# A change to a kernel

A Trainium2 kernel in raw Bass. Each change is traced through the code before it is run; then its result is given, and at the end why.

## The inputs

The reference program's inputs, by name, type and shape:

~~~text
L0_attn_x: float32 [4, 1024, 128]
L0_attn_Wqkv_w: float32 [384, 128]
L0_attn_Wqkv_b: float32 [384]
L0_attn_gn_w: float32 [128]
L0_attn_gn_b: float32 [128]
L0_attn_out_w: float32 [128, 128]
L0_attn_out_b: float32 [128]
L0_ffn_router_w: float32 [16, 128]
L0_ffn_bias: float32 [16]
L0_ffn_gate_w: float32 [16, 128, 128]
L0_ffn_up_w: float32 [16, 128, 128]
L0_ffn_down_w: float32 [16, 128, 128]
L0_ffn_sh_gate_w: float32 [128, 256]
L0_ffn_sh_up_w: float32 [128, 256]
L0_ffn_sh_down_w: float32 [256, 128]
~~~

## The kernel

This version passes the check below. Parts that the changes do not touch are left out, as marked.

~~~python
from contextlib import ExitStack
import concourse.bass as bass
from concourse import mybir
F32 = mybir.dt.float32
F32R = mybir.dt.float32r
ALU = mybir.AluOpType
ACT = mybir.ActivationFunctionType
AX = mybir.AxisListType
P = 128
HEAD = 4
EPS = 1e-5
GROUPS, PER_GROUP = 4, 4
# ... lines 13 to 16 left out
TILES = BLOCK // P
NEAR_ZERO = 2.0 ** -24
TAKEN = -2.0 ** 126
FIRSTS = (3.0e38, 2.5e38, 2.0e38, 1.5e38)
def macaron_kernel(nc, x, Wqkv_w, Wqkv_b, gn_w, gn_b, out_w, out_b, router_w, bias,
                   gate_w, up_w, down_w, sh_gate_w, sh_up_w, sh_down_w, out):
    BATCH, SEQ, D = x.shape
    E = router_w.shape[0]
    UNITS = SHARED + E
    PAIR = 2 * UNITS
    BT = SEQ // P
# ... lines 28 to 31 left out
    ATT0, ATT1 = 2, BATCH + 2
# ... lines 33 to 43 left out
    SQUARE = 32
    ATT_OPS = 18
    ATT_ACT = 9
    ATT_PE = 8
    GROUP_OPS = 6
    assert D == P and BT * P == SEQ and NBLK == 2 * BATCH and E == GROUPS * PER_GROUP
    x_v = x.rearrange("b (p j) d -> b p j d", j=BT)
    out_v = out.rearrange("b (p h j) d -> b h p j d", h=2, j=TILES)
    ctx = ExitStack()
    with ctx:
        def sb(name, shape, dt=F32):
            return ctx.enter_context(nc.sbuf_tensor(name, shape, dt))
        def pb(name):
            return ctx.enter_context(nc.psum_tensor(name, [P, 512], F32))
        def sem(name):
            return ctx.enter_context(nc.semaphore(name))
        X = sb("X", [P, BATCH * BT, P])
        W_in = sb("W_in", [P, UNITS, 3, P])
        W_hi = sb("W_hi", [P, UNITS, 3, P], F32R)
        W_lo = sb("W_lo", [P, UNITS, 3, P], F32R)
        XT = sb("XT", [P, BLOCK])
        XT_hi = sb("XT_hi", [P, 2, BLOCK], F32R)
        XT_lo = sb("XT_lo", [P, 2, BLOCK], F32R)
        S = sb("S", [P, 2, BLOCK])
# ... lines 68 to 72 left out
        YT = sb("YT", [P, BLOCK])
# ... lines 74 to 83 left out
        XN = sb("XN", [P, TILES, P])
# ... lines 85 to 100 left out
        ones = sb("ones", [P, P])
        ident = sb("ident", [P, P])
        warm = sb("warm", [P, 1])
        half = sb("half", [P, BT])
        before = sb("before", [P, TILES, GROUPS, GROUPS])
        blk1 = sb("blk1", [P, P])
        R_in = sb("R_in", [E, P])
        RT = sb("RT", [P, E])
# ... lines 109 to 114 left out
        WkT = sb("WkT", [P, P])
        WvT = sb("WvT", [P, P])
        WoT = sb("WoT", [P, P])
        bk = sb("bk", [P, 1])
        bvb = sb("bvb", [P, P])
        bob = sb("bob", [P, P])
        gw = sb("gw", [P, 1])
        gb = sb("gb", [P, 1])
        ast = sb("ast", [P, BT, 6])
        adiff = sb("adiff", [P, BT])
        asq = sb("asq", [P, BT])
        anmean = sb("anmean", [P, BT])
# ... lines 127 to 136 stand in the diff
        Gn = sb("Gn", [P, P])
        Gc = sb("Gc", [P, P + 1])
        Mf = sb("Mf", [P, P])
        Mm = sb("Mm", [P, P])
        AT = sb("AT", [P, P + 1])
        Am = sb("Am", [P, P])
        columns = sb("columns", [P, 2, SQUARE])
        across = sb("across", [P, SQUARE])
        head_sums = sb("head_sums", [P, SQUARE // HEAD])
        dev = sb("dev", [P, 1])
        gvar = sb("gvar", [P, 1])
        dmean = sb("dmean", [P, 1])
        grstd = sb("grstd", [P, 1])
        gsc1 = sb("gsc1", [P, 1])
        zb = sb("zb", [P, P])
        ATs = sb("ATs", [P, P])
# ... lines 153 to 158 stand in the diff
        gateP = [pb("gateP0"), pb("gateP1")]
        upP = [pb("upP0"), pb("upP1")]
        yP = pb("yP")
        prepP = pb("prepP")
        backP = pb("backP")
        attP = pb("attP")
        combT = nc.dram_tensor("combT", [STEPS, E, BLOCK], F32, kind="Internal").ap()
        x_rows = nc.dram_tensor("x_rows", [STEPS, BLOCK, P], F32, kind="Internal").ap()
        y_rows = nc.dram_tensor("y_rows", [STEPS, BLOCK, P], F32, kind="Internal").ap()
        xa_rows = nc.dram_tensor("xa_rows", [BATCH, SEQ, P], F32, kind="Internal").ap()
        x_first, x_rest = sem("x_first"), sem("x_rest")
        w_in = [sem(f"w_in{i}") for i in range(1 + E // ESEM)]
        router_in, small_in = sem("router_in"), sem("small_in")
        ebias_in, x_second, x_third = sem("ebias_in"), sem("x_second"), sem("x_third")
        const_seq = sem("const_seq")
        w_hi_done, w_lo_done = sem("w_hi_done"), sem("w_lo_done")
        setup_psum, setup_sb = sem("setup_psum"), sem("setup_sb")
        gate_done, up_done, down_done = sem("gate_done"), sem("up_done"), sem("down_done")
        silu_done, mul_done = sem("silu_done"), sem("mul_done")
        gate_weighted = sem("gate_weighted")
        high_done, low_done = sem("high_done"), sem("low_done")
        y_copied, y_turned, x_updated = sem("y_copied"), sem("y_turned"), sem("x_updated")
        y_stored, y_in, rows_stored, rows_in = sem("y_stored"), sem("y_in"), sem("rows_stored"), sem("rows_in")
        stats_seq, rstd_ready, xn_ready = sem("stats_seq"), sem("rstd_ready"), sem("xn_ready")
        xt_done, xt_hi_ready, xt_lo_ready = sem("xt_done"), sem("xt_hi_ready"), sem("xt_lo_ready")
        xt_ready = sem("xt_ready")
        logits_done, silu_route, route_seq = sem("logits_done"), sem("silu_route"), sem("route_seq")
        router_split, logits_turned, logits_summed = sem("router_split"), sem("logits_turned"), sem("logits_summed")
        norm_seq = sem("norm_seq")
        row_added = sem("row_added")
        ct_done, ct_ready, ct_stored = sem("ct_done"), sem("ct_ready"), sem("ct_stored")
        spread_done = sem("spread_done")
        cb_in = [sem(f"cb_in{i}") for i in range(E // CSEM)]
        stored = sem("stored")
        up_half, mul_half, high_half, low_half = sem("up_half"), sem("mul_half"), sem("high_half"), sem("low_half")
        y_half, y_back_half, x_half = sem("y_half"), sem("y_back_half"), sem("x_half")
        att_seq = sem("att_seq")
# ... lines 196 to 202 stand in the diff
        first_turned, first_copied, first_high = sem("first_turned"), sem("first_copied"), sem("first_high")
        down_in, down_hi_done, down_lo_done = sem("down_in"), sem("down_hi_done"), sem("down_lo_done")
        spread_square = sem("spread_square")
        block = ctx.enter_context(nc.Block())
        first_up = (upP[0], upP[1], attP, yP, upP[0], upP[1])
        first_weights = (backP, prepP, backP, attP)
        HALVES = (slice(0, BLOCK // 2), slice(BLOCK // 2, BLOCK))
        def unit_at(step, w):
# ... lines 211 to 221 left out
        def _(sp):
            sp.dma_start(X[:, 0:TILES, :], x_v[0][:, 0:TILES, :]).then_inc(x_first, 16)
            sp.dma_start(R_in[:, :], router_w).then_inc(router_in, 16)
            sp.dma_start(ebias[:, :], bias.unsqueeze(0).broadcast_to([P, E])).then_inc(ebias_in, 16)
            sp.dma_start(X[:, TILES:BT, :], x_v[0][:, TILES:BT, :]).then_inc(x_second, 16)
            for i, w in enumerate((sh_gate_w, sh_up_w)):
                sp.dma_start(W_in[:, 0:SHARED, i, :],
                             w.rearrange("d (s f) -> d s f", s=SHARED)).then_inc(w_in[0], 16)
            for g in range(E // ESEM):
                if g == 1:
                    sp.dma_start(W_in[:, 0:SHARED, 2, :],
                                 sh_down_w.rearrange("(s f) d -> f s d", s=SHARED)).then_inc(down_in, 16)
                for i, w in enumerate((gate_w, up_w, down_w)):
                    sp.dma_start(W_in[:, SHARED + g * ESEM:SHARED + (g + 1) * ESEM, i, :],
                                 w[g * ESEM:(g + 1) * ESEM].rearrange("e k m -> k e m")
                                 ).then_inc(w_in[1 + g], 16)
            sp.dma_start(X[:, BT:2 * BT, :], x_v[1]).then_inc(x_third, 16)
            small = ((Wq[:, 0:P], Wqkv_w[0:P]),
# ... lines 240 to 246 left out
                        (bvb[:, :], Wqkv_b[2 * P:3 * P].unsqueeze(0).broadcast_to([P, P])),
                        (bob[:, :], out_b.unsqueeze(0).broadcast_to([P, P])))
            def spread_weights(t):
                sp.wait_ge(ct_ready, t + 1)
                if t < 2:
                    sp.dma_start(combT[t].rearrange("e (j p) -> (e j) p", p=P),
                                 CT).then_inc(ct_stored, 16)
                else:
                    squares = combT[t].rearrange("e (j a c) -> a (e j) c", j=TILES, c=SQUARE)
                    for a in range(P // SQUARE):
                        sp.dma_start(squares[a].rearrange("(m r) c -> r m c", r=SQUARE),
                                     CTB[a * SQUARE:(a + 1) * SQUARE, :].rearrange("r (m c) -> r m c", c=SQUARE)
                                     ).then_inc(ct_stored, 16)
            def load_weights(t):
                sp.wait_ge(ct_stored, weights_stored(t))
                for g in range(SPREAD // CSEM if t == 0 else 0, E // CSEM):
                    if t > 0:
                        sp.wait_ge(gate_weighted, E * (t - 1) + (g + 1) * CSEM)
                    src = combT[t:t + 1, g * CSEM:(g + 1) * CSEM, :]
                    sp.dma_start(CB[:, g * CSEM:(g + 1) * CSEM, :],
                                 src.broadcast_to([P, CSEM, BLOCK])).then_inc(cb_in[g], 16)
            def turn_output(t):
                sp.wait_ge(y_turned, t + 1)
                squares = y_rows[t].rearrange("(m c) (b r) -> b c m r", c=SQUARE, r=SQUARE)
                for b in range(P // SQUARE):
                    sp.dma_start(squares[b], YB[b * SQUARE:(b + 1) * SQUARE, :]
                                 .rearrange("c (m r) -> c m r", r=SQUARE)).then_inc(y_stored, 16)
                sp.wait_ge(y_stored, 64 * (t + 1))
                if t > 0:
                    sp.wait_ge(x_updated, t)
                sp.dma_start(YP[:, :, :], y_rows[t].rearrange("(j p) d -> p j d", p=P)).then_inc(y_in, 16)
            def store_rows(t):
                sp.wait_ge(xn_ready, 2 * (t + 1))
                sp.dma_start(x_rows[t].rearrange("(j p) d -> p j d", p=P),
                             XN[:, :, :]).then_inc(rows_stored, 16)
            def load_squares(t):
                sp.wait_ge(rows_stored, 16 * (t - 2))
                sp.wait_ge(xt_ready, t)
                squares = x_rows[t].rearrange("(m c) (b r) -> b c m r", c=SQUARE, r=SQUARE)
                for b in range(P // SQUARE):
# ... lines 287 to 295 stand in the diff
                    sp.wait_ge(w_lo_done, UNITS)
                else:
                    sp.wait_ge(xat_ready, 2 * b)
                squares = xa_rows[b].rearrange("(m c) (b r) -> b c m r", c=SQUARE, r=SQUARE)
                for i in range(P // SQUARE):
                    sp.dma_start(XAB[i * SQUARE:(i + 1) * SQUARE, :].rearrange("c (m r) -> c m r", r=SQUARE),
                                 squares[i]).then_inc(xa_in, 16)
            def store(t):
                sp.wait_ge(x_updated, t + 1)
                blk = t - NBLK
                sp.dma_start(out_v[blk // 2, blk % 2],
                             X[:, blk * TILES:(blk + 1) * TILES, :]).then_inc(stored, 16)
            spread_weights(0)
            load_weights(0)
            for b in range(2, BATCH):
                sp.dma_start(X[:, b * BT:(b + 1) * BT, :], x_v[b]).then_inc(x_rest, 16)
            for dst, src in small:
                sp.dma_start(dst, src).then_inc(small_in, 16)
            spread_weights(1)
            load_weights(1)
            for t in range(1, STEPS):
                turn_output(t - 1)
                attention = t % 2 == 0 and ATT0 <= t // 2 < ATT1
                if attention:
                    store_attention_rows(t // 2 - ATT0)
# ... lines 321 to 324 left out
                if attention:
                    load_attention_squares(t // 2 - ATT0)
# ... lines 327 to 331 left out
            for h in range(2):
                sp.wait_ge(x_half, h + 1)
                tiles = slice(h * TILES // 2, (h + 1) * TILES // 2)
                sp.dma_start(out_v[BATCH - 1, 1][:, tiles, :],
                             X[:, (NBLK - 1) * TILES:NBLK * TILES, :][:, tiles, :]).then_inc(stored, 16)
            sp.wait_ge(stored, 16 * (NBLK + 1))
        @block.gpsimd
        def _(pool):
            def split_low(unit):
                pool.wait_ge(w_hi_done, unit + 1)
                pool.tensor_tensor(W_lo[:, unit, :, :], W_in[:, unit, :, :],
                                   W_hi[:, unit, :, :].bitcast(F32),
                                   ALU.subtract).then_inc(w_lo_done, 1)
            def split_activations(n, slot):
                pool.wait_ge(high_done, n + 1)
                pool.tensor_tensor(A_lo[:, slot, :], A[:, slot, :], A_hi[:, slot, :].bitcast(F32),
                                   ALU.subtract).then_inc(low_done, 1)
# ... lines 349 to 358 left out
            def residual(t, blk):
                pool.wait_ge(y_in, 16 * (t + 1))
                xb = X[:, blk * TILES:(blk + 1) * TILES, :]
                pool.tensor_tensor(xb, xb, YP[:, :, :], ALU.add).then_inc(x_updated, 1)
            def next_low(t, q):
                pool.wait_ge(xt_hi_ready, t + 1)
                pool.tensor_tensor(XT_lo[:, q, :], XT[:, :], XT_hi[:, q, :].bitcast(F32),
                                   ALU.subtract).then_inc(xt_lo_ready, 1)
            pool.memset(ident[:, :], 0.0).then_inc(const_seq, 1)
            pool.memset(half[:, :], -0.5).then_inc(const_seq, 1)
            pool.memset(ones[:, :], 1.0).then_inc(const_seq, 1)
# ... lines 370 to 374 left out
            pool.memset(Gc[:, :], 0.0).then_inc(const_seq, 1)
# ... lines 376 to 389 left out
            def pair(p, first, attention, last):
                n = PAIR * p
                for u in range(PAIR):
                    w, s = u % UNITS, u // UNITS
                    early = first and s == 0
                    if early and u == 0:
                        pool.wait_ge(down_hi_done, 1)
                        pool.tensor_tensor(W_lo[:, 0:SHARED, 2, :], W_in[:, 0:SHARED, 2, :],
                                           W_hi[:, 0:SHARED, 2, :].bitcast(F32),
                                           ALU.subtract).then_inc(down_lo_done, 1)
                    if early and u in SPLIT_AT:
                        split_low(SPLIT_AT[u])
                    if first and u == 13:
# ... lines 403 to 410 stand in the diff
                        residual(2 * p + s - 1, 2 * ((p - 1 + s) % BATCH) + (1 - s))
                    if w == 0 and not early and not (last and s == 1):
                        next_low(2 * p + s + 1, (s + 1) % 2)
                    if attention and u == 5:
                        pool.wait_ge(att_seq, ATT_OPS * (p - ATT0) + 6)
                        pool.tensor_tensor(arstd[:, :], avar[:, :], half[:, :],
                                           ALU.pow).then_inc(att_pow, 1)
# ... lines 418 to 423 stand in the diff
                                           ALU.pow).then_inc(att_pow, 1)
                    if not (first and u == 0):
                        split_activations(n + u - 1, (u - 1) % SLOTS)
                    if attention and u in (33, 34):
                        g = u - 33
                        if g == 0:
                            pool.wait_ge(att_seq, ATT_OPS * (p - ATT0 + 1))
                        xb = X[:, bass.ds((p - ATT0) * BT + g * TILES, TILES), :]
                        pool.tensor_tensor(xb, xb, brow[:, :].unsqueeze(1).broadcast_to([P, TILES, P]),
                                           ALU.add).then_inc(row_added, 1)
            pool.wait_ge(w_hi_done, SHARED)
            pool.tensor_tensor(W_lo[:, 0:SHARED, 0:2, :], W_in[:, 0:SHARED, 0:2, :],
                               W_hi[:, 0:SHARED, 0:2, :].bitcast(F32), ALU.subtract).then_inc(w_lo_done, SHARED)
# ... lines 437 to 441 left out
            for p in range(1, ATT0):
                pair(p, False, False, False)
            for p in range(ATT0, ATT1):
# ... lines 445 to 449 left out
        def _(pe):
# ... lines 451 to 467 left out
            def transpose_next(t):
# ... lines 469 to 471 left out
                for j in range(TILES):
                    mm = pe.transpose(prepP[:, j * P:(j + 1) * P], XN[:, j, :], ident[:, :])
                mm.then_inc(xt_done, 1)
            def transpose_first():
                for h, bank in enumerate((prepP, upP[1])):
                    pe.wait_ge(xn_ready, h + 1)
                    for j in range(TILES // 2):
                        mm = pe.transpose(bank[:, j * P:(j + 1) * P], XN[:, h * TILES // 2 + j, :], ident[:, :])
                    if h == 0:
                        mm.then_inc(first_turned, 1)
                    else:
                        mm.then_inc(xt_done, 1)
            def logits(t):
                if t < 2:
# ... lines 486 to 490 left out
                    for j in range(TILES):
                        if t == 0 and j == TILES // 2:
                            pe.wait_ge(xt_ready, 1)
                        mm = pe.matmul(backP[:, j * E:(j + 1) * E], XT[:, j * P:(j + 1) * P], RT[:, :],
                                       start=True, stop=True)
                    mm.then_inc(logits_done, 1)
# ... lines 497 to 502 left out
                b = (t - 1) // 2 - ATT0
                if t % 2 and 0 < b <= BATCH:
                    pe.wait_ge(attended, 2 * b)
                router = RT4[:, :, :, :].rearrange("p a e i -> p (a e i)")
                pe.wait_ge(xt_hi_ready, t + 1)
                pe.matmul(backP[:, :], router, XT_hi[:, t % 2, :], start=True, stop=False)
                pe.wait_ge(xt_lo_ready, t + 1)
                pe.matmul(backP[:, :], router, XT_lo[:, t % 2, :], start=False, stop=True).then_inc(logits_done, 1)
            def transpose_weights(t):
                pe.wait_ge(route_seq, ROUTE_OPS * (t + 1))
                if isinstance(t, int) and t == 0:
                    pe.wait_ge(mul_done, 1)
# ... lines 515 to 535 stand in the diff
                    pe.matmul(attP[:, 2 * P:3 * P], Wq[:, 0:P], Mm[:, :],
                              start=True, stop=True).then_inc(att_pe, 1)
                if u == 21:
                    pe.wait_ge(att_act, ATT_ACT * b + 5)
                    pe.matmul(attP[:, 0:P + 1], Am[:, :], Gc[:, :], start=True, stop=True).then_inc(att_pe, 1)
                if u == 30:
                    pe.wait_ge(att_act, ATT_ACT * b + 8)
                    pe.matmul(attP[:, 0:P], ATs[:, :], WoT[:, :], start=True, stop=True)
                    pe.matmul(attP[:, P:2 * P], zb[:, :], WoT[:, :], start=True, stop=True).then_inc(att_pe, 1)
                if u == 33:
                    pe.wait_ge(att_act, ATT_ACT * b + 9)
                    for g, bank in enumerate((attP, backP)):
                        pe.wait_ge(xat_ready, 2 * b + 1 + g)
                        if g == 0:
                            pe.wait_ge(att_seq, v + 18)
                        for j in range(TILES):
                            mm = pe.matmul(bank[:, j * P:(j + 1) * P], XAT[:, g * TILES + j, :], Bm[:, :],
                                           start=True, stop=True)
                        mm.then_inc(att_pe, 1)
            def spread(e):
                for j in range(TILES):
                    c = e * TILES + j
                    mm = pe.transpose(first_weights[e][:, j * P:(j + 1) * P],
                                      comb[:, c:c + 1].broadcast_to([P, P]), ident[:, :])
                mm.then_inc(spread_done, 1)
            def keep_busy(count):
                for _ in range(count):
                    pe.matmul(yP[:, 0:P], ones[:, :], ones[:, :], start=True, stop=True)
# ... lines 564 to 604 left out
            def pair(p, first, attention, last):
                n, t0 = PAIR * p, 2 * p
                if first:
                    first_units()
                for u in range(6 if first else 0, PAIR + (LAG if last else 0)):
                    w, s = u % UNITS, u // UNITS
                    if u < PAIR:
                        if first and u < UNITS:
# ... lines 613 to 616 left out
                        for i, (dst, done, left) in enumerate(((gateP[u % 2], gate_done, left),
                                                               (upP[u % 2], up_done, (mul_done, n + u - 1)))):
                            if first and u == 6 and i == 0:
# ... lines 620 to 634 left out
                    if first and u == 20:
                        pe.wait_ge(small_in, 16 * 10)
                        pe.wait_ge(ct_ready, 2)
                        for i, matrix in enumerate((Wk_in, Wv_in, Wo_in)):
                            mm = pe.transpose(attP[:, i * P:(i + 1) * P], matrix[:, :], ident[:, :])
                        mm.then_inc(setup_psum, 1)
                    early = first and s == 0
                    if not (last and s >= 1):
                        if w == (7 if early else 1):
                            logits(t0 + s + 1)
                    if early and w == 17:
                        transpose_next(2)
                    if attention:
                        attention_stage(u, p - ATT0)
# ... lines 649 to 657 left out
            for p in range(1, ATT0):
                pair(p, False, False, False)
            for p in range(ATT0, ATT1):
# ... lines 661 to 664 left out
            for h, bank in enumerate((backP, prepP)):
                pe.wait_ge(y_half, h + 1)
                for j in range(h * TILES // 2, (h + 1) * TILES // 2):
                    mm = pe.transpose(bank[:, j * P:(j + 1) * P], YT[:, j * P:(j + 1) * P], ident[:, :])
                mm.then_inc(y_back_half, 1)
        @block.scalar
        def _(act):
            def split_high(unit):
                if unit >= SHARED and (unit - SHARED) % ESEM == 0:
                    act.wait_ge(w_in[1 + (unit - SHARED) // ESEM], 48)
                act.copy(W_hi[:, unit, :, :], W_in[:, unit, :, :]).then_inc(w_hi_done, 1)
            def split_shared_high():
                act.wait_ge(w_in[0], 32)
                act.copy(W_hi[:, 0:SHARED, 0:2, :], W_in[:, 0:SHARED, 0:2, :]).then_inc(w_hi_done, SHARED)
            def split_down_high():
                act.wait_ge(down_in, 16)
                act.copy(W_hi[:, 0:SHARED, 2, :], W_in[:, 0:SHARED, 2, :]).then_inc(down_hi_done, 1)
            def copy_y(t):
                act.wait_ge(down_done, UNITS * (t + 1))
                if isinstance(t, int) and t == STEPS - 1:
                    act.wait_ge(y_turned, t)
                    for h in range(2):
                        cols = HALVES[h]
                        act.copy(YT[:, cols], yP[:, cols]).then_inc(y_half, 1)
# ... lines 689 to 691 left out
                act.activation(YT[:, :], yP[:, :], ACT.Identity, scale=0.5).then_inc(y_copied, 1)
            def normalise(t, blk, part):
# ... lines 694 to 698 left out
                for j in range(part * TILES // 2, (part + 1) * TILES // 2):
                    ins = act.activation(XN[:, j, :], X[:, bass.ds(blk * TILES + j, 1), :]
                                         .rearrange("p o d -> p (o d)"), ACT.Identity,
                                         scale=rstd[:, j:j + 1], bias=shift[:, j:j + 1])
                ins.then_inc(xn_ready, 1)
            def next_full(t):
# ... lines 705 to 707 left out
                act.copy(XT[:, :], prepP[:, :]).then_inc(xt_ready, 1)
            def next_high(t, q):
                act.wait_ge(xt_ready, t + 1)
                act.copy(XT_hi[:, q, :], XT[:, :]).then_inc(xt_hi_ready, 1)
# ... lines 712 to 714 left out
            def copy_weights(t):
                act.wait_ge(ct_done, t + 1)
                if not (isinstance(t, int) and t == 0):
                    act.wait_ge(ct_stored, 16 * t)
                act.copy(CT, (upP[0], attP)[t][0:E * TILES, 0:P]).then_inc(ct_ready, 1)
            def attention_stage(u, b):
                if 6 <= u < 10:
                    if u == 6:
                        act.wait_ge(att_pow, 3 * b + 2)
                    for j in range(2 * (u - 6), 2 * (u - 5)):
# ... lines 725 to 741 stand in the diff
                    act.copy(Am[:, :], attP[:, 2 * P:3 * P]).then_inc(att_act, 1)
                if u == 29:
                    act.wait_ge(att_pow, 3 * b + 3)
                    act.activation(gsc1[:, :], grstd[:, :], ACT.Identity, scale=gw[:, :]).then_inc(att_act, 1)
                    act.wait_ge(att_act, ATT_ACT * b + 6)
                    act.activation(ATs[:, :], AT[:, 0:P], ACT.Identity,
                                   scale=gsc1[:, :]).then_inc(att_act, 1)
                    act.activation(zb[:, :], dmean[:, :].broadcast_to([P, P]), ACT.Identity,
                                   scale=gsc1[:, :], bias=gb[:, :]).then_inc(att_act, 1)
                if u == 31:
                    act.wait_ge(att_pe, ATT_PE * b + 6)
                    act.copy(Bm[:, :], attP[:, 0:P]).then_inc(att_act, 1)
            def round_high(n, v, filled):
                if isinstance(n, int) and n + v + 1 == PAIR * PAIRS:
                    act.wait_ge(down_done, n + v + 1 - SLOTS)
                    for h, cols in enumerate(HALVES):
                        act.wait_ge(mul_half, h + 1)
                        act.copy(A_hi[:, v % SLOTS, cols], A[:, v % SLOTS, cols]).then_inc(high_half, 1)
# ... lines 760 to 763 left out
                act.copy(A_hi[:, v % SLOTS, :], A[:, v % SLOTS, :]).then_inc(high_done, 1)
            HIGH_AT = {0: (3,), 1: (4, 5), 3: (6, 7, 8, 9), 4: (10,), 5: (11,), 7: (12,), 8: (13,),
                       9: (14,), 10: (15,), 11: (16,), 12: (17,)}
            def pair(p, first, attention, last):
                n, t0 = PAIR * p, 2 * p
                for u in range(PAIR + (LAG + 1 if last else 0)):
                    w, s = u % UNITS, u // UNITS
                    if w == LAG and not (first and s == 0):
                        copy_y(t0 + s - 1)
                    if u < PAIR:
                        act.wait_ge(gate_done, n + u + 1)
                        if unit_at(t0 + s, w) < SHARED:
                            if not (first and u < 2):
                                act.wait_ge(mul_done, n + u - 1)
                            dst = S[:, u % 2, :]
                        elif first and u < SHARED + SPREAD:
# ... lines 780 to 785 left out
                    if w == 0 and not first and not (last and s >= 1):
                        next_high(t0 + s + 1, (s + 1) % 2)
                    if first:
# ... lines 789 to 792 left out
                    if first and u == 6:
                        act.wait_ge(setup_sb, 1)
                        act.copy(RT4[:, :, :, 0], RT[:, :].unsqueeze(1).broadcast_to([P, P // SQUARE, E])
                                 ).then_inc(router_split, 1)
                    if first and u == 20:
                        act.wait_ge(setup_psum, 2)
                        for i, matrix in enumerate((WkT, WvT, WoT)):
                            act.copy(matrix[:, :], attP[:, i * P:(i + 1) * P]).then_inc(setup_sb, 1)
                    if first and u in (3, 4):
# ... lines 802 to 808 left out
                    elif u <= PAIR and not (first and u < 5):
                        round_high(n, u - 1, not (first and u - 1 < SLOTS))
                    early = first and s == 0
                    if not (last and s >= 1):
                        if first and u in (6, UNITS):
                            next_full(s + 1)
                        if first and u in (6, UNITS):
                            next_high(s + 1, (s + 1) % 2)
                        if w == (9 if early else 3):
# ... lines 818 to 825 stand in the diff
            act.wait_ge(const_seq, 2)
            act.activation(warm[:, :], half[:, 0:1], ACT.Silu)
            act.wait_ge(setup_psum, 1)
            act.copy(RT[:, :], attP[:, 3 * P:3 * P + E]).then_inc(setup_sb, 1)
            split_shared_high()
            for h, cols in enumerate(HALVES):
                if h == 0:
                    act.wait_ge(first_copied, 1)
                    act.copy(XT_hi[:, 0, cols], XT[:, cols]).then_inc(first_high, 1)
                else:
                    act.wait_ge(xt_ready, 1)
                    act.copy(XT_hi[:, 0, cols], XT[:, cols]).then_inc(xt_hi_ready, 1)
# ... lines 838 to 840 left out
            for p in range(1, ATT0):
                pair(p, False, False, False)
            for p in range(ATT0, ATT1):
# ... lines 844 to 848 left out
        def _(dve):
            def merge_stats(seq, base, halves, nmean_out, var_out, tmp):
                dve.wait_ge(seq, base + 1)
                dve.tensor_tensor(tmp[:, 0, :], halves[:, :, 1], halves[:, :, 4], ALU.add)
                dve.tensor_tensor(tmp[:, 1, :], halves[:, :, 1], halves[:, :, 4], ALU.subtract)
                dve.tensor_tensor(tmp[:, 2, :], halves[:, :, 2], halves[:, :, 5], ALU.add).then_inc(seq, 1)
# ... lines 855 to 857 left out
                dve.tensor_scalar(tmp[:, 4, :], tmp[:, 2, :], 1.0 / P, EPS, ALU.mult,
                                  ALU.add).then_inc(seq, 1)
                dve.wait_ge(seq, base + 3)
                dve.tensor_tensor(var_out, tmp[:, 3, :], tmp[:, 4, :], ALU.add).then_inc(seq, 1)
            def merge_in_psum(v, part):
                sums = attP[:, 0:2 * BT].rearrange("p (j c) -> p j c", c=2)
                diffp, within = attP[:, 2 * BT:3 * BT], attP[:, 3 * BT:4 * BT]
                means = ast[:, :, 1]
                if part == 0:
                    dve.wait_ge(att_seq, v + 1)
                    both = ast[:, :, :].rearrange("p j (h c) -> p j c h", h=2)[:, :, 1:3, :]
                    dve.tensor_reduce(sums, both, AX.X, ALU.add).then_inc(att_seq, 1)
                if part == 1:
                    dve.wait_ge(att_seq, v + 2)
                    for dst in (adiff[:, :], diffp):
                        ins = dve.scalar_tensor_tensor(dst, means, 2.0, sums[:, :, 0], ALU.mult, ALU.subtract)
                    ins.then_inc(att_seq, 1)
                    dve.tensor_scalar(anmean[:, :], sums[:, :, 0], -0.5, None, ALU.mult)
                    dve.tensor_scalar(within, sums[:, :, 1], 1.0 / P, EPS, ALU.mult,
                                      ALU.add).then_inc(att_seq, 1)
                if part == 2:
                    dve.wait_ge(att_seq, v + 3)
                    dve.scalar_tensor_tensor(asq[:, :], adiff[:, :], 0.25, diffp, ALU.mult,
                                             ALU.mult).then_inc(att_seq, 1)
                if part == 3:
                    dve.wait_ge(att_seq, v + 5)
                    dve.tensor_tensor(avar[:, :], asq[:, :], within, ALU.add).then_inc(att_seq, 1)
            def rows(t, blk):
                for j in range(TILES):
                    ins = dve.bn_stats(bst[:, j, :], X[:, bass.ds(blk * TILES + j, 1), :]
                                       .rearrange("p o d -> p (o d)"))
                ins.then_inc(stats_seq, 1)
            def next_stats(t, part):
# ... lines 891 to 895 left out
                if part == 0:
# ... lines 897 to 899 left out
                    dve.tensor_reduce(sums, both, AX.X, ALU.add).then_inc(stats_seq, 1)
                if part == 1:
                    dve.wait_ge(stats_seq, base + 2)
                    for dst in (parts[:, 0, :], diffp):
                        dve.scalar_tensor_tensor(dst, bst[:, :, 1], 2.0, sums[:, :, 0], ALU.mult, ALU.subtract)
                    dve.tensor_scalar(nmean[:, :], sums[:, :, 0], -0.5, None, ALU.mult)
                    dve.tensor_scalar(within, sums[:, :, 1], 1.0 / P, EPS, ALU.mult,
                                      ALU.add).then_inc(stats_seq, 1)
# ... lines 908 to 911 left out
                if part == 3:
                    dve.wait_ge(spread_square, t)
                    dve.tensor_tensor(vareps[:, :], parts[:, 1, :], within, ALU.add).then_inc(stats_seq, 1)
# ... lines 915 to 926 left out
            def turn_logits(t):
                dve.wait_ge(logits_done, t + 1)
                for a in range(P // SQUARE):
                    group = slice(a * SQUARE, (a + 1) * SQUARE)
                    own = backP[group, :].rearrange("p (j a c) -> p a j c", j=TILES, c=SQUARE)[:, a]
                    ins = dve.transpose(lgT[group, :].rearrange("p (j c) -> p j c", c=SQUARE), own)
                ins.then_inc(logits_turned, 1)
            def sum_logits(t):
                dve.wait_ge(logits_turned, t - 1)
                dve.tensor_reduce(prepP[:, 0:TILES * E], lgT[:, :].rearrange("p (k i) -> p k i", i=2), AX.X,
                                  ALU.add).then_inc(logits_summed, 1)
            def route(t, part):
# ... lines 939 to 950 left out
                if part == 1:
# ... lines 952 to 954 left out
                    dve.scalar_tensor_tensor(lg[:, :, :].rearrange("p t e -> p (t e)"), near_f, NEAR_ZERO,
                                             flat, ALU.mult, ALU.add).then_inc(route_seq, 1)
# ... lines 957 to 963 left out
                if part == 4:
                    dve.wait_ge(route_seq, base + 4)
                    for dst in (sel[:, :, :], selp):
                        dve.tensor_tensor(dst, score, ebias[:, :].unsqueeze(1).broadcast_to([P, TILES, E]),
                                          ALU.add).then_inc(route_seq, 1)
                if part == 5:
# ... lines 970 to 972 left out
                    dve.tensor_tensor(pairs3[:, :, 0:2], sel4[:, :, 0:2], selp4[:, :, 2:4],
                                      ALU.add).then_inc(route_seq, 1)
                if part == 6:
                    dve.wait_ge(route_seq, base + 7)
                    dve.tensor_reduce(pairs3[:, :, 2], hi2[:, :, :], AX.X, ALU.add).then_inc(route_seq, 1)
                if part == 7:
                    dve.wait_ge(route_seq, base + 9)
                    dve.tensor_reduce(gsc[:, :, :].rearrange("p t g -> p (t g)"), pairs3[:, :, :],
                                      AX.X, ALU.max).then_inc(route_seq, 1)
                    dve.tensor_reduce(gscp.rearrange("p t g -> p (t g)"), pairs3[:, :, :],
                                      AX.X, ALU.max).then_inc(route_seq, 1)
# ... lines 984 to 994 left out
                if part == 10:
                    dve.wait_ge(route_seq, base + 14)
                    dve.tensor_reduce(grank, ahead[:, :, :, :, :].rearrange("p t g a h -> p (t g) (a h)"),
                                      AX.X, ALU.add).then_inc(route_seq, 1)
# ... lines 999 to 1007 left out
                if part == 13:
# ... lines 1009 to 1013 left out
                    dve.scalar_tensor_tensor(mk, gm, -1.0, pk, ALU.add, ALU.add).then_inc(route_seq, 1)
                if part == 14:
                    dve.wait_ge(route_seq, base + 18)
                    for j in range(TILES):
                        ins = dve.max(top8[:, j, :], masked[:, j, :])
                    ins.then_inc(route_seq, 1)
                if part == 15:
                    dve.wait_ge(route_seq, base + 19)
                    for j in range(TILES):
                        ins = dve.match_replace(left8[:, j, :], top8[:, j, :], masked[:, j, :], TAKEN)
                    ins.then_inc(route_seq, 1)
# ... lines 1025 to 1028 left out
                if part == 17:
                    dve.wait_ge(route_seq, base + 21)
                    dve.tensor_reduce(wsump, wsel, AX.X, ALU.add).then_inc(norm_seq, 1)
                if part == 18:
                    dve.wait_ge(norm_seq, 3 * t + 1)
                    dve.tensor_scalar(wsum[:, :], wsump, 1e-20, None, ALU.add).then_inc(norm_seq, 1)
# ... lines 1035 to 1060 left out
            def group_across(b, i):
                dve.wait_ge(att_seq, ATT_OPS * b + 14 + 2 * i)
                dve.transpose(across[:, :], columns[:, i, :]).then_inc(group_seq, 1)
            def group_sums(b, i):
                dve.wait_ge(group_seq, GROUP_OPS * b + 3 * i + 1)
                dve.tensor_reduce(head_sums[:, :], across[:, :].rearrange("p (g c) -> p g c", c=HEAD), AX.X,
                                  ALU.add).then_inc(group_seq, 1)
# ... lines 1068 to 1072 left out
            def attention_between(u, b):
                if u in (3, 4):
                    merge_in_psum(ATT_OPS * b, 2 * (u - 3))
# ... lines 1076 to 1079 left out
                if u == 25:
                    dve.wait_ge(group_seq, GROUP_OPS * b + 3)
                    dve.scalar_tensor_tensor(dmean[:, :], group_at(0), -1.0 / HEAD, AT[:, P:P + 1],
                                             ALU.mult, ALU.add)
                    dve.scalar_tensor_tensor(dev[:, :], group_at(0), -1.0 / HEAD, chmean, ALU.mult,
                                             ALU.add).then_inc(att_seq, 1)
# ... lines 1086 to 1089 left out
            def attention_stage(u, b):
                v = ATT_OPS * b
                if u < 3:
                    if u == 0:
                        dve.wait_ge(x_updated, 2 * b + 2)
                    for j in range(3 * u, min(3 * u + 3, BT)):
                        ins = dve.bn_stats(ast[:, j, :], X[:, bass.ds(b * BT + j, 1), :]
                                           .rearrange("p o d -> p (o d)"))
                    if u == 2:
# ... lines 1099 to 1114 stand in the diff
                    dve.scalar_tensor_tensor(Gc[:, 0:P], attP[:, 2 * P:3 * P], nmu[:, :], Gn[:, :],
                                             ALU.mult, ALU.add).then_inc(att_seq, 1)
                if u == 18:
                    dve.wait_ge(att_pe, ATT_PE * b + 3)
                    dve.scalar_tensor_tensor(attP[:, P:2 * P], rv[:, :], bk[:, :], attP[:, 0:P],
                                             ALU.mult, ALU.add).then_inc(att_seq, 1)
                    dve.wait_ge(att_seq, v + 11)
                    dve.tensor_tensor(Mm[:, :], attP[:, P:2 * P], blk1[:, :], ALU.mult).then_inc(att_seq, 1)
# ... lines 1123 to 1129 stand in the diff
                    dve.wait_ge(att_seq, v + 14)
                    dve.tensor_reduce(spread_var, quad[:, :], AX.X, ALU.add)
                if u == 24:
                    group_back(b, 0)
                if u == 25:
                    dve.wait_ge(att_seq, v + 15)
                    dve.scalar_tensor_tensor(dev2, dev[:, :], dev[:, :], spread_var,
                                             ALU.mult, ALU.add).then_inc(att_seq, 1)
                if u == 26:
                    group_sums(b, 1)
                if u == 27:
                    dve.wait_ge(group_seq, GROUP_OPS * b + 6)
                    dve.tensor_scalar(gvar[:, :], group_at(1), 1.0 / HEAD, EPS, ALU.mult,
                                      ALU.add).then_inc(att_seq, 1)
# ... lines 1144 to 1148 left out
                if u == 32:
                    dve.wait_ge(att_act, ATT_ACT * b + 9)
                    dve.tensor_tensor(brow[:, :], attP[:, P:2 * P], bob[:, :], ALU.add).then_inc(att_seq, 1)
                if u in (34, 35):
                    g, bank = u - 34, (attP, backP)[u - 34]
                    xb = X[:, bass.ds(b * BT + g * TILES, TILES), :].rearrange("p j d -> p (j d)")
                    dve.wait_ge(att_pe, ATT_PE * b + 7 + g)
                    dve.wait_ge(row_added, 2 * b + 1 + g)
                    dve.tensor_tensor(xb, bank[:, :], xb, ALU.add).then_inc(attended, 1)
# ... lines 1158 to 1188 left out
            def pair(p, first, attention, last):
                n, t0 = PAIR * p, 2 * p
                for u in range(PAIR):
                    w, s = u % UNITS, u // UNITS
                    early = first and s == 0
                    routed = not early and not (last and s == 1)
                    if w == 1 and not early and not last:
# ... lines 1196 to 1205 left out
                    if attention:
                        attention_between(u, p - ATT0)
                    if unit >= SHARED:
                        dve.wait_ge(gate_weighted, E * (t0 + s) + unit - SHARED + 1)
                    if last and u == PAIR - 1:
# ... lines 1211 to 1226 left out
                    if not (last and s == 1):
                        if early and u == 7:
                            dve.wait_ge(xt_hi_ready, 2)
                            dve.tensor_tensor(XT_lo[:, 1, :], prepP[:, :], XT_hi[:, 1, :].bitcast(F32),
                                              ALU.subtract).then_inc(xt_lo_ready, 1)
# ... lines 1232 to 1264 left out
            for j in range(TILES):
                ins = dve.tensor_scalar(XN[:, j, :], X[:, j, :], nmean[:, j:j + 1], rstd[:, j:j + 1],
# ... lines 1267 to 1339 left out
~~~

## The check

Each version is built for the chip and then run in the instruction-level simulator with its race detector on. The run must end, and the outputs must be finite and agree with the reference within bounds. A version can fail by a data race, a semaphore race, a deadlock, NaN or inf, wrong values, a read of memory that it has not written, or a refusal by the build. The simulator fills memory that was never written with NaN and refuses most reads of bytes that still belong to an earlier tile.

## Change 1, to the kernel above

~~~diff
--- before.py
+++ after.py
@@ -127,10 +127,8 @@
         avar = sb("avar", [P, BT])
         arstd = sb("arstd", [P, BT])
         ashift = sb("ashift", [P, BT])
-        XA = sb("XA", [P, BT, P + 1])
+        XH = sb("XH", [P, BT, 2, P], F32R)
         lgT = sb("lgT", [P, P])
-        GS = sb("GS", [P, P + 1])
-        s_row = sb("s_row", [P, P])
         nmu = sb("nmu", [P, 1])
         P1 = sb("P1", [P, P])
         rv = sb("rv", [P, P])
@@ -153,6 +151,11 @@
         Bm = P1
         quad = Gn
         XAB = W_in[:, 0:3, :, :].rearrange("p u i d -> p (u i d)")[:, 0:BT * P]
+        XA = W_in[:, 6:9, :, :].rearrange("p u i d -> p (u i) d")[:, 0:BT, :]
+        spare = W_in[:, 9:12, :, :].rearrange("p u i d -> p (u i d)")
+        XS = spare[:, 0:2 * P].rearrange("p (h d) -> p h d", h=2)
+        GS, Q, s_row, HL = (spare[:, 2 * P:3 * P], spare[:, 3 * P:4 * P], spare[:, 4 * P:5 * P],
+                            spare[:, 5 * P:6 * P + 1])
         XAT = W_in[:, 3:6, :, :].rearrange("p u i d -> p (u i) d")[:, 0:BT, :]
         brow = Mf
         chmean, dev2 = columns[:, 0, 0:1], columns[:, 1, 0:1]
@@ -196,7 +199,8 @@
         att_pow = sem("att_pow")
         att_pe = sem("att_pe")
         att_act = sem("att_act")
-        xa_ready = sem("xa_ready")
+        xa_half, xa_high, xa_low = sem("xa_half"), sem("xa_high"), sem("xa_low")
+        xa_summed, gram_seq = sem("xa_summed"), sem("gram_seq")
         xa_stored, xa_in, xat_ready = sem("xa_stored"), sem("xa_in"), sem("xat_ready")
         attended = sem("attended")
         group_seq = sem("group_seq")
@@ -287,9 +291,9 @@
                     sp.dma_start(XB[b * SQUARE:(b + 1) * SQUARE, :].rearrange("c (m r) -> c m r", r=SQUARE),
                                  squares[b]).then_inc(rows_in, 16)
             def store_attention_rows(b):
-                sp.wait_ge(xa_ready, b + 1)
+                sp.wait_ge(xa_half, 2 * (b + 1))
                 sp.dma_start(xa_rows[b].rearrange("(j p) d -> p j d", p=P),
-                             XA[:, :, 0:P]).then_inc(xa_stored, 16)
+                             XA[:, :, :]).then_inc(xa_stored, 16)
             def load_attention_squares(b):
                 sp.wait_ge(xa_stored, 16 * (b + 1))
                 if b == 0:
@@ -403,8 +407,6 @@
                         pool.wait_ge(router_split, 1)
                         pool.tensor_tensor(RT4[:, :, :, 1], RT[:, :].unsqueeze(1).broadcast_to([P, P // SQUARE, E]),
                                            RT4[:, :, :, 0].bitcast(F32), ALU.subtract).then_inc(router_split, 1)
-                    if first and u == 24:
-                        pool.memset(XA[:, :, :], 1.0)
                     if w == (14 if early else 3) and not last:
                         step_rstd(2 * p + s + 2)
                     if w == 13 and not early:
@@ -418,6 +420,12 @@
                         pool.wait_ge(att_pow, 3 * (p - ATT0) + 1)
                         pool.tensor_tensor(ashift[:, :], anmean[:, :], arstd[:, :],
                                            ALU.mult).then_inc(att_pow, 1)
+                    if attention and u in (9, 11):
+                        h = (u - 9) // 2
+                        pool.wait_ge(xa_high, 2 * (p - ATT0) + h + 1)
+                        half_tiles = slice(h * TILES, (h + 1) * TILES)
+                        pool.tensor_tensor(XH[:, half_tiles, 1, :], XA[:, half_tiles, :],
+                                           XH[:, half_tiles, 0, :].bitcast(F32), ALU.subtract).then_inc(xa_low, 1)
                     if attention and u == 28:
                         pool.wait_ge(att_seq, ATT_OPS * (p - ATT0) + 17)
                         pool.tensor_tensor(grstd[:, :], gvar[:, :], half[:, 0:1],
@@ -515,21 +523,28 @@
                 pe.transpose((upP[0], attP)[t][:, 0:P], comb[:, :], ident[:, :]).then_inc(ct_done, 1)
             def attention_stage(u, b):
                 v = ATT_OPS * b
-                if u == 11:
-                    pe.wait_ge(xa_ready, b + 1)
+                if u == 12:
+                    pe.wait_ge(xa_summed, 2 * (b + 1))
+                    for h in range(2):
+                        pe.matmul(attP[:, 2 * P:2 * P + 1], XS[:, h, :], ones[:, 0:1], start=(h == 0), stop=(h == 1))
+                    pe.wait_ge(xa_low, 2 * (b + 1))
                     for j in range(BT):
-                        mm = pe.matmul(attP[:, 0:P + 1], XA[:, j, 0:P], XA[:, j, :],
+                        mm = pe.matmul(attP[:, 0:2 * P], XH[:, j, 0, :], XH[:, j, :, :].rearrange("p h d -> p (h d)"),
                                        start=(j == 0), stop=(j == BT - 1))
                     mm.then_inc(att_pe, 1)
                 if u == 14:
-                    pe.wait_ge(att_act, ATT_ACT * b + 3)
-                    pe.matmul(attP[:, 0:P], GS[:, 0:P], WvT[:, :], start=True, stop=True)
+                    pe.wait_ge(att_act, ATT_ACT * b + 2)
+                    pe.wait_ge(gram_seq, 2 * b + 1)
+                    pe.matmul(attP[:, 0:P], GS[:, :], WvT[:, :], start=True, stop=True)
                     pe.matmul(attP[:, P:2 * P], s_row[:, :], WvT[:, :], start=True, stop=True)
+                    pe.matmul(attP[:, 3 * P:4 * P], HL[:, 0:P], WkT[:, :], start=True, stop=True)
                     pe.matmul(attP[:, 2 * P:3 * P], s_row[:, :], ident[:, :],
                               start=True, stop=True).then_inc(att_pe, 1)
                 if u == 17:
                     pe.wait_ge(att_seq, v + 10)
-                    pe.matmul(attP[:, 0:P], WkT[:, :], P1[:, :], start=True, stop=True).then_inc(att_pe, 1)
+                    pe.matmul(attP[:, 0:P], WkT[:, :], P1[:, :], start=True, stop=False)
+                    pe.wait_ge(att_act, ATT_ACT * b + 3)
+                    pe.matmul(attP[:, 0:P], Q[:, :], WvT[:, :], start=False, stop=True).then_inc(att_pe, 1)
                 if u == 19:
                     pe.wait_ge(att_seq, v + 12)
                     pe.matmul(attP[:, 0:P + 1], Mm[:, :], Wq[:, :], start=True, stop=True)
@@ -725,17 +740,23 @@
                         ins = act.activation(XA[:, j, 0:P], X[:, bass.ds(b * BT + j, 1), :]
                                              .rearrange("p o d -> p (o d)"), ACT.Identity,
                                              scale=arstd[:, j:j + 1], bias=ashift[:, j:j + 1])
-                    if u == 9:
-                        ins.then_inc(xa_ready, 1)
-                if u == 12:
+                        if j % TILES == TILES - 1:
+                            ins.then_inc(xa_half, 1)
+                if u == 9:
+                    act.wait_ge(xa_half, 2 * (b + 1))
+                    act.copy(XH[:, TILES:BT, 0, :], XA[:, TILES:BT, :]).then_inc(xa_high, 1)
+                if u == 8:
+                    act.wait_ge(xa_half, 2 * b + 1)
+                    act.copy(XH[:, 0:TILES, 0, :], XA[:, 0:TILES, :]).then_inc(xa_high, 1)
+                if u == 13:
                     act.wait_ge(att_pe, ATT_PE * b + 1)
-                    act.copy(GS[:, :], attP[:, 0:P + 1]).then_inc(att_act, 1)
-                if u == 13:
+                    act.copy(HL[:, :], attP[:, P:2 * P + 1]).then_inc(att_act, 1)
                     act.wait_ge(att_act, ATT_ACT * b + 1)
                     act.activation(s_row[:, :], ones[:, :], ACT.Identity,
-                                   scale=GS[:, P:P + 1]).then_inc(att_act, 1)
-                    act.activation(Gn[:, :], attP[:, 0:P], ACT.Identity,
-                                   scale=1.0 / SEQ).then_inc(att_act, 1)
+                                   scale=HL[:, P:P + 1]).then_inc(att_act, 1)
+                if u == 16:
+                    act.wait_ge(att_seq, ATT_OPS * b + 10)
+                    act.copy(Q[:, :], attP[:, 3 * P:4 * P]).then_inc(att_act, 1)
                 if u == 20:
                     act.wait_ge(att_pe, ATT_PE * b + 4)
                     act.copy(AT[:, :], attP[:, 0:P + 1]).then_inc(att_act, 1)
@@ -818,8 +839,8 @@
                             route_silu(t0 + s + 1)
                         if early and w == 17:
                             copy_weights(1)
-                    if w in ((15, 16) if early else (10 if attention and s == 0 else 9,)) and not last:
-                        for part in (w - 15,) if early else (0, 1):
+                    if w in ((15, 16) if early else (10, 11) if attention and s == 0 else (9,)) and not last:
+                        for part in (w - 15,) if early else (w - 10,) if attention and s == 0 else (0, 1):
                             normalise(t0 + s + 2, 2 * ((p + 1) % BATCH) + s, part)
                     if attention:
                         attention_stage(u, p - ATT0)
@@ -1099,16 +1120,25 @@
                         ins.then_inc(att_seq, 1)
                 if u in (3, 4):
                     merge_in_psum(v, 2 * (u - 3) + 1)
+                if u in (8, 10):
+                    h = (u - 8) // 2
+                    dve.wait_ge(xa_half, 2 * b + h + 1)
+                    dve.tensor_reduce(XS[:, h, :], XA[:, h * TILES:(h + 1) * TILES, :].rearrange("p j d -> p d j"),
+                                      AX.X, ALU.add).then_inc(xa_summed, 1)
                 if u == 13:
                     dve.wait_ge(att_act, ATT_ACT * b + 1)
-                    dve.tensor_scalar(Gc[:, P:P + 1], GS[:, P:P + 1], 1.0 / SEQ, None,
+                    dve.tensor_tensor(GS[:, :], attP[:, 0:P], HL[:, 0:P], ALU.add).then_inc(gram_seq, 1)
+                    dve.scalar_tensor_tensor(Gn[:, :], HL[:, 0:P], 2.0, attP[:, 0:P], ALU.mult,
+                                             ALU.add).then_inc(gram_seq, 1)
+                    dve.tensor_scalar(Gc[:, P:P + 1], HL[:, P:P + 1], 1.0 / SEQ, None,
                                       ALU.mult).then_inc(att_seq, 1)
-                    dve.tensor_scalar(nmu[:, :], GS[:, P:P + 1], -1.0 / SEQ / SEQ, None,
+                    dve.tensor_scalar(nmu[:, :], HL[:, P:P + 1], -1.0 / SEQ, None,
                                       ALU.mult).then_inc(att_seq, 1)
                 if u == 15:
                     dve.wait_ge(att_pe, ATT_PE * b + 2)
                     dve.wait_ge(att_seq, v + 8)
-                    dve.scalar_tensor_tensor(P1[:, :], bvb[:, :], GS[:, P:P + 1], attP[:, 0:P],
+                    dve.wait_ge(gram_seq, 2 * (b + 1))
+                    dve.scalar_tensor_tensor(P1[:, :], bvb[:, :], HL[:, P:P + 1], attP[:, 0:P],
                                              ALU.mult, ALU.add)
                     dve.scalar_tensor_tensor(rv[:, :], bvb[:, :], float(SEQ), attP[:, P:2 * P],
                                              ALU.mult, ALU.add).then_inc(att_seq, 1)
@@ -1123,7 +1153,8 @@
                 if u == 22:
                     dve.wait_ge(att_pe, ATT_PE * b + 5)
                     dve.wait_ge(att_act, ATT_ACT * b + 5)
-                    dve.tensor_tensor(quad[:, :], attP[:, 0:P], AT[:, 0:P], ALU.mult).then_inc(att_seq, 1)
+                    dve.scalar_tensor_tensor(quad[:, :], attP[:, 0:P], 1.0 / SEQ, AT[:, 0:P], ALU.mult,
+                                             ALU.mult).then_inc(att_seq, 1)
                     dve.tensor_tensor(chmean, attP[:, P:P + 1], AT[:, P:P + 1],
                                       ALU.add).then_inc(att_seq, 1)
                 if u == 23:
~~~

### Trace

1. The hunks, in diff order.
- Buffers: `XA`, `GS`, `s_row` lose their own SBUF; `XH` [P, BT, 2, P] F32R is new.
- Views: `XA` lies in `W_in` units 6 to 8; `XS`, `GS`, `Q`, `s_row`, `HL` lie in units 9 to 11.
- Semaphores: `xa_ready` goes; `xa_half`, `xa_high`, `xa_low`, `xa_summed`, `gram_seq` come.
- sp: `store_attention_rows` waits `xa_half` and stores all of `XA`.
- Pool: the memset of `XA` goes; at u 9 and 11 the low parts of `XH` are written.
- PE: u 12 makes column sums and a two-part Gram product in `attP`; u 14 gains a product into columns 384:512; u 17 becomes an accumulation of two.
- ACT: high copies at u 8 and 9; `HL` and `s_row` at u 13; `Q` at u 16; `normalise` parts move to w 10 and 11.
- DVE: `XS` at u 8 and 10; `GS`, `Gn`, `Gc` column and `nmu` at u 13; a new wait at u 15; a scaled `quad` at u 22.

2. Do the views fit? Three units hold 3*3*128 = 1152 floats. `XA` takes BT*P = 1024, since ACT stages 6 to 9 cover two tiles each, so BT = 8 and TILES = 4. `spare` ends at 6*128+1 = 769. `XAB` and `XAT` use units 0 to 5, so nothing overlaps. UNITS is SHARED+16, so index 12 is in range. SBUF falls by `XA`, `GS`, `s_row` (1032+129+128 floats) and rises by 2048 floats, 759 floats net, about 3 KiB; the full total cannot be formed from the printed lines.

3. Is `W_in` dead before `XA` is written? ACT writes `XA` in pair 2. ACT has by then passed `gate_done` for pairs 0 and 1, and PE used every unit's split weights there. The ordering is transitive through the `W_lo` products. The old memset is no longer needed: column P of `XA` has vanished, and the sum is now made from `XS`.

4. Counts for b = 0. `xa_half` gets 1 at j = 3 (u 7) and 2 at j = 7 (u 9). At u 8 ACT waits for 1 and copies tiles 0:4; at u 9 it waits for 2 after issuing the last tiles. `xa_high` reaches 1, then 2; Pool at u 9 waits for 1, at u 11 for 2; `xa_low` reaches 2. DVE at u 8 waits for `xa_half` 1, at u 10 for 2. PE at u 12 waits for `xa_summed` 2 and `xa_low` 2. For b = 1 each target advances by 2. No cycle appears here.

5. Does the u 12 accumulation in one bank break? The sum group in column 256 finishes before the Gram group starts. The Trainium skill's PSUM page says a starting matmul clears the bank's bits but not its data, so column 256 keeps its sum. The Gram group writes columns 0:256 over all j. `HL` then reads 128:257, picking up the cross product and the sum. Intact.

6. Algebra. Let H be hi^T hi and L be hi^T lo; the wanted matrix is H+L+L^T. `GS` = H+L, used as the transposed operand, gives (H+L^T)WvT. `Q` = L^T WkT, and `Q`^T WvT = Wk L WvT, the missing term. `Gn` = H+2L serves only a quadratic form, where L and L^T agree. `nmu` is now -s/SEQ and `quad` scales by 1/SEQ, matching the removed scale. Values agree if the order holds.

7. Counts on `att_act`: `HL` 1, `s_row` 2, `Q` 3, `AT` 4, `Am` 5, then 6, 7, 8 at u 29 and 9 for `Bm`. ATT_ACT = 9 stands. `att_seq`: 6 after the merges, `Gc` column 7, `nmu` 8, `rv` 9, `Gc` 10, then 11 and 12 at u 18. Consistent.

8. Who still reads `attP` columns 0:128 when PE starts u 14? DVE at u 13 issues `GS` (reads `attP[:, 0:P]`, `gram_seq` to 2b+1), and next `dve.scalar_tensor_tensor(Gn[:, :], HL[:, 0:P], 2.0, attP[:, 0:P], ...)`, `gram_seq` to 2b+2. PE at u 14 waits `pe.wait_ge(gram_seq, 2 * b + 1)` and at once writes `attP[:, 0:P]`. For b = 0 the value 1 signals only `GS`; the `Gn` read is the instruction after it.

9. Could another wait cover that read? `att_act` 9b+2 is raised by `s_row`, which depends on `HL` alone. In the old code `Gn` was ACT's third increment and PE waited for 9b+3, which protected this read; that wait has gone. PE's iteration 14 also waits `mul_done` n+13, which is the product of unit 12, from before DVE's iteration 13. The wait for `gram_seq` 2b+2 exists, but on DVE at u 15, not on PE. PE's down-product waits are left out; they concern units LAG behind. No printed line orders the `Gn` read before the matmul that overwrites its source.

10. What does that mean on the chip? The PSUM page says a TensorE write and a VectorE read in one bank and quadrant at once collide; here even the bytes are the same.

11. A second place: ACT at u 16 reads `attP[:, 3P:4P]` into `Q` after `att_seq` 10, while PE at u 17 waits for the same 10 and starts the first matmul into `attP[:, 0:P]`; its wait for `att_act` 9b+3 comes only after that. The columns differ, but bank and quadrants are the same, so this pair is unordered as well.

12. Operand legality: each new DVE instruction has at most one PSUM tensor input, Pool touches SBUF only, and `XH` is written as F32R by ACT and Pool. The split `normalise` parts 0 and 1 fall at w 10 and 11 in order. No refusal is seen.

13. Weighing: arithmetic and counts hold, and nothing points to a deadlock. The `Gn` read against the u 14 matmul is met first, in the first attention pair, with no ordering wait; the `Q` copy against u 17 follows. The forecast is a data race in `attP`.

Verdict before the run: it fails with a data race (chance of passing: 13 in 100).

### Result

The version failed with a data race.

~~~text
PsumBankConflict: PSUM bank conflict (core 0): PE WRITE(attP) and the earlier DVE READ(attP) both use PSUM bank 7, partitions 0-31, and nothing orders them: the earlier instruction is DVE instruction #490 and engine PE is only synchronized with DVE instructions through #489.
Prior Instruction I-8271 : DVE TensorScalarPtr out=[dt.float32@Gn_set:[[128, 128], [1, 128]]] in=[dt.float32@W_in_set+4096:[[6912, 128], [1, 128]], 2, dt.float32@attP_set:[[512, 128], [1, 128]]] op0=AluOpType.mult reverse0=False op1=AluOpType.add reverse1=False apply_transpose=False is_tensor_scalar_addr=False is_scalar_tensor_tensor=True is_tensor_tensor_scan=False negate_second_output=False  update:S[gram_seq]++1
Current Instruction I-2662 :  PE Matmult wait:S[gram_seq]>=1 out=[dt.float32@attP_set:[[512, 128], [1, 128]]] in=[dt.float32@WvT_set:[[128, 128], [1, 128]], dt.float32@W_in_set+3712:[[6912, 128], [1, 128]]] start_tensor_calc=True stop_tensor_calc=True tile_size=(128, 128) tile_position=(0, 0) 
~~~

## Trying a fix

Step 8 found this fault: DVE instruction #490 is the `Gn` read of `attP`, incrementing `gram_seq`, while PE's wait `gram_seq>=1` reaches only #489, `GS`. PE must wait for `2 * b + 2`. Step 11's unordered `Q` copy needs `att_act` before u 17's first matmul.

~~~diff
--- before.py
+++ after.py
@@ -535,5 +535,5 @@
                 if u == 14:
                     pe.wait_ge(att_act, ATT_ACT * b + 2)
-                    pe.wait_ge(gram_seq, 2 * b + 1)
+                    pe.wait_ge(gram_seq, 2 * b + 2)
                     pe.matmul(attP[:, 0:P], GS[:, :], WvT[:, :], start=True, stop=True)
                     pe.matmul(attP[:, P:2 * P], s_row[:, :], WvT[:, :], start=True, stop=True)
@@ -543,6 +543,6 @@
                 if u == 17:
                     pe.wait_ge(att_seq, v + 10)
+                    pe.wait_ge(att_act, ATT_ACT * b + 3)
                     pe.matmul(attP[:, 0:P], WkT[:, :], P1[:, :], start=True, stop=False)
-                    pe.wait_ge(att_act, ATT_ACT * b + 3)
                     pe.matmul(attP[:, 0:P], Q[:, :], WvT[:, :], start=False, stop=True).then_inc(att_pe, 1)
                 if u == 19:
~~~

Both reads of bank 7 now finish before PE writes it. DVE issues the `Gn` increment at u 13 without needing PE's u 14 products, and the `att_act` wait already stood one line later, so neither edit should close a cycle. No count or buffer changes. The remaining risk is a fault hidden behind this one: the two `normalise` parts at w 10 and 11, the reuse of `W_in`, or numerical bounds, all partly dependent on left-out lines. Chance of passing: 85 in 100.

The patched version passed the check.

The pass confirms that the first edit removes the reported conflict and that neither edit deadlocks or spoils the values in the simulator; the patched version was not run on a chip. The patch cures the fault and keeps the whole change. It gives up only overlaps inside one bank: u 14 with the `Gn` read, u 17's first matmul with the `Q` copy. No run tested the second edit alone, so its need is not proven by a run.

## Why change 1 failed

In the kernel before the change, ACT made `Gn` from `attP` at u 13, with the third `att_act` increment of the attention stage, and PE waited for 9b+3 before the u 14 matmuls. The change moved that read to DVE.

The rule comes from the Trainium skill's PSUM page: a TensorE write and a VectorE or ScalarE read in one bank and quadrant must be ordered, whatever the columns. By that page, overlapping accesses raise an error and the reader mostly gets wrong data.

The trace in hindsight. The forecast of the failure was right, by the right cause; steps 8 and 9 decided it and hold.

Step 11 named a second unordered pair. The run stopped before reaching it, so no message shows it; in the patched version the `att_act` wait stands before both u 17 matmuls. The pass also bears out the algebra of step 6 and the counts of steps 4 and 7 in the simulator.

Step 2 left the SBUF total open, and the build accepted it; its BT = 8 was inferred from the printed loops. Step 9's remark on PE's down-product waits rested on left-out lines.

To carry over. When a PSUM read moves to another engine, find which increment the next TensorE write to that bank waits for, and check that it belongs to the last read of the bank's quadrants that the write touches, or to something ordered after that read, rather than to an earlier one.
